# A change to a kernel

A Trainium2 kernel in raw Bass for eight cores. Each change is traced through the code before it is run; then its result is given, and at the end why.

## The inputs

From the reference program:

~~~python
kernel_name = 'mk_prb_d1_jaxref_2048_1448e3'
def setup_inputs(seed: int = 0):
    np.random.seed(seed)
    _w = jnp.asarray
    def _L0_attn_setup():
        import jax, jax.numpy as jnp
        import numpy as np
        B, T, D, S = (8, 4096, 2048, 64)
        key = jax.random.key(seed)
        ks = jax.random.split(key, 7)
        sd_in = 1.0 / np.sqrt(D)
        sd_s = 1.0 / np.sqrt(S)
        x = jax.random.normal(ks[0], (B, T, D), jnp.float32)
        Wa = jax.random.uniform(ks[1], (S, D), jnp.float32, -sd_in, sd_in)
        ba = jax.random.uniform(ks[2], (S,), jnp.float32, -sd_in, sd_in)
        Wb = jax.random.uniform(ks[3], (S, D), jnp.float32, -sd_in, sd_in)
        bb = jax.random.uniform(ks[4], (S,), jnp.float32, -sd_in, sd_in)
        Wout = jax.random.uniform(ks[5], (D, S), jnp.float32, -sd_s, sd_s)
        bout = jax.random.uniform(ks[6], (D,), jnp.float32, -sd_s, sd_s)
        return {'x': x, 'Wa': Wa, 'ba': ba, 'Wb': Wb, 'bb': bb, 'Wout': Wout, 'bout': bout}
    _L0_attn_in = _L0_attn_setup()
    def _L0_ffn_setup():
        import jax, jax.numpy as jnp
        import numpy as np
        B, S, D_IN, D_OUT = (4, 2048, 2048, 2048)
        EPS = 1e-10
        key = jax.random.key(seed)
        kx, kw, kb = jax.random.split(key, 3)
        x = jax.random.normal(kx, (B, S, D_IN), dtype=jnp.float32)
        weight = jax.random.normal(kw, (D_OUT, D_IN), dtype=jnp.float32) * 0.02
        bias = jax.random.normal(kb, (D_OUT,), dtype=jnp.float32) * 0.02
        return {'x': x, 'weight': weight, 'bias': bias}
    _L0_ffn_in = _L0_ffn_setup()
    _d = {
        "L0_attn_x": _L0_attn_in["x"],
        "L0_attn_Wa": _L0_attn_in["Wa"],
        "L0_attn_ba": _L0_attn_in["ba"],
        "L0_attn_Wb": _L0_attn_in["Wb"],
        "L0_attn_bb": _L0_attn_in["bb"],
        "L0_attn_Wout": _L0_attn_in["Wout"],
        "L0_attn_bout": _L0_attn_in["bout"],
        "L0_ffn_weight": _L0_ffn_in["weight"],
        "L0_ffn_bias": _L0_ffn_in["bias"],
    }
    _x0 = _d["L0_attn_x"]
    _d["L0_attn_x"] = jax.random.normal(jax.random.fold_in(jax.random.key(seed), 1), (8, 4096, 2048), dtype=_x0.dtype)
    del _x0
    return _d
~~~

## The kernel

This version passes the check below. Parts that the changes do not touch are left out, as marked.

~~~python
import numpy as np
from contextlib import ExitStack
import concourse.bass as bass
import concourse.mybir as mybir
from concourse.bass_utils import run_bass_kernel_spmd
F32 = mybir.dt.float32
BF16 = mybir.dt.bfloat16
F16 = mybir.dt.float16
F8 = mybir.dt.float8e4
I32 = mybir.dt.int32
I16 = mybir.dt.int16
AF = mybir.ActivationFunctionType
OP = mybir.AluOpType
AX = mybir.AxisListType
T, D, S = 4096, 2048, 64
TT = 128
NT = T // TT
NCH = D // 128
NQ = 4
QW = D // NQ
NBANK = 6
# ... lines 22 to 28 stand in the diff
EPS_LN = 1e-5
ABS_ACT = [c for c in range(NCH - 1) if c % 2 == 0]
ABS_DVE = [c for c in range(NCH - 1) if c % 2 == 1]
N_AA = len(ABS_ACT) + 2
N_AD = len(ABS_DVE) + 2
RND_DVE = [0, 4, 8, 12, 15]
RND_ACT = [c for c in range(NCH) if c not in RND_DVE]
PIECES = [(0, HD), (HD, D)]
NPC = len(PIECES)
PLAIN = ([(1, 2)] + [(0, q) for q in range(NQ)] + [(1, 0), (1, 1), (1, 3)]
         + [(2, q) for q in range(NQ)] + [(3, 2), (3, 3), (3, 0), (3, 1)])
# ... lines 40 to 70 stand in the diff
def normed(t, half):
    return POS[t] + 1 if t < TURNED else TURNED + 2 * (POS[t] - TURNED) + half + 1
def build():
    nc = bass.Bass("TRN2", target_bir_lowering=False)
    x_d = nc.dram_tensor("x", [T, D], F32, kind="ExternalInput").ap()
    wt_d = nc.dram_tensor("wt", [D - 128, D], F32, kind="ExternalInput").ap()
    wl_d = nc.dram_tensor("wl", [2 * 128, HD], F32, kind="ExternalInput").ap()
    wab_d = nc.dram_tensor("wab", [128, NCH * 128], F32, kind="ExternalInput").ap()
    bab_d = nc.dram_tensor("bab", [128, 1], F32, kind="ExternalInput").ap()
    wo_d = nc.dram_tensor("wo", [S, D], F32, kind="ExternalInput").ap()
    bo_d = nc.dram_tensor("bo", [1, D], F32, kind="ExternalInput").ap()
    bi_d = nc.dram_tensor("bi", [1, D], F32, kind="ExternalInput").ap()
    idn_d = nc.dram_tensor("idn", [128, 128], F16, kind="ExternalInput").ap()
    y_d = nc.dram_tensor("y", [T, D], F32, kind="ExternalOutput").ap()
    with ExitStack() as est:
        e = est.enter_context
        def sb(name, shape, dt):
            return e(nc.sbuf_tensor(name, shape, dt))
        def sem(name):
            return e(nc.semaphore(name))
# ... lines 91 to 97 stand in the diff
        wo1 = sb("wo1", [128, QW], BF16)
        sa = sb("sa", [64, 2 * TT], F32)
        sb0 = sb("sb0", [64, 2 * TT], F32)
        hs = sb("hs", [64, 2 * TT], F32)
        h_in = sb("h_in", [64, 1], F32)
        bab = sb("bab_s", [128, 1], F32)
        sidn = sb("sidn", [128, 128], F16)
        ones = sb("ones", [128, 128], F32)
        acc = sb("acc", [128, N_AA + N_AD + 1], F32)
        scl = sb("scl", [128, 1], F32)
        inv = sb("inv", [128, 1], F32)
        ninv = sb("ninv", [128, 1], F32)
# ... lines 110 to 122 left out
        s_x = [sem(f"s_x{i}") for i in range(NSX)]
        s_st = [sem(f"s_st{i}") for i in range(NSX)]
        s_w = [sem(f"s_w{c}") for c in range(NCH)]
        s_wl = sem("s_wl")
        s_idn = sem("s_idn")
        s_bab = sem("s_bab")
        s_bo = sem("s_bo")
        s_bi = sem("s_bi")
        s_wabl = sem("s_wabl")
        s_wol = sem("s_wol")
        s_wo2 = sem("s_wo2")
        s_brow = sem("s_brow")
        s_ms = sem("s_ms")
        s_aa = sem("s_aa")
        s_ad = sem("s_ad")
        s_sum = sem("s_sum")
        s_inv = sem("s_inv")
        s_hrow = sem("s_hrow")
# ... lines 141 to 147 stand in the diff
        s_mv = sem("s_mv")
        s_stats = sem("s_stats")
        s_xnb = sem("s_xnb")
        s_tr = sem("s_tr")
        s_xnT = sem("s_xnT")
        s_dt = [sem(f"s_dt{h}") for h in range(2)]
        s_ab = sem("s_ab")
        s_tanh = sem("s_tanh")
        s_scan = sem("s_scan")
        s_hsb = sem("s_hsb")
        s_unit = sem("s_unit")
        s_ev = sem("s_ev")
        s_v = sem("s_v")
        block = e(nc.Block())
        ptr = pt[:, :].bitcast(F16)
        def wslot(c):
            return wbuf[:, c * D:(c + 1) * D]
        wh = wbuf[:, :].bitcast(F16)
        def wpart(c, lo, hi):
            return wh[:, 2 * D * c + lo:2 * D * c + hi]
# ... lines 168 to 175 stand in the diff
            return wpair(slot, lo, lo + QW // 2).bitcast(F8) if n == 2 else \
                wpart(slot, lo, lo + QW // 2).bitcast(F8)
        def sin(i):
            return wpart(HC + i - 1, QW, HD)
        wint = xnT[:, 3 * D:4 * D].bitcast(I16)
# ... lines 181 to 187 stand in the diff
            if b == NBANK:
                return pt[:, :]
            return pu[:, b * QW:(b + 1) * QW]
        def sfac(n, i):
            c = {1: 0, 2: 1, 3: 2, 4: 3 + n % 2}[i]
            return wpart(c, HD, D)
# ... lines 194 to 238 stand in the diff
        TAILB = 3
        @block.sync
        def _(sync):
# ... lines 242 to 255 stand in the diff
                        out=xT(t, half * HD, (half + 1) * HD).rearrange(
                            "p (c w) -> p c w", c=HC),
                        in_=xnb[:, half, :]).then_inc(s_dt[half], 16)
            load(0)
            load(1)
            for c in range(NCH - 1):
# ... lines 262 to 264 left out
            c = NCH - 1
            sync.dma_start(out=wbuf[:, c * D:c * D + HD],
                           in_=wl_d[0:128, :]).then_inc(s_w[c], 16)
            sync.dma_start(out=wbuf[:, c * D + HD:(c + 1) * D],
                           in_=wl_d[128:256, :]).then_inc(s_wl, 16)
            sync.wait_ge(s_w[c], 16)
            sync.wait_ge(s_wl, 16)
            load(2)
            load(3)
# ... lines 274 to 285 stand in the diff
            for p in range(2, NP):
                m = p + 2
                a, b = 2 * p, 2 * p + 1
# ... lines 289 to 308 stand in the diff
                    if p + 1 < NP:
                        store(a, HD, D, done(p, "R"))
                    else:
                        store(a, HD, HD + QW, done(p, "R", 0))
                        store(a, HD + QW, HD + QW + QW // 2, done(p, "R"))
                        store(a, HD + QW + QW // 2, D, done(p, "R") + 1)
            for i in range(NSX):
                tiles = len(range(i, NT, NSX))
                more = 32 if i == (NT - 2) % NSX else 0
                sync.wait_ge(s_st[i], 32 * tiles + more)
        @block.scalar
        def _(scalar):
            scalar.dma_start(out=sidn[:, :], in_=idn_d[:, :]).then_inc(s_idn, 16)
            scalar.dma_start(out=xs(4)[64:65, :], in_=bo_d[:, :]).then_inc(s_bo, 16)
            scalar.dma_start(out=xs(5)[64:65, :], in_=bi_d[:, :]).then_inc(s_bi, 16)
            def norm(t):
                scalar.wait_ge(s_stats, POS[t] + 1 if t >= TURNED or t in (2, 3) else
                               t // 2 * 2 + 2)
                if t == 3:
                    scalar.wait_ge(s_tern, NCH + NPC - 1)
                elif 4 <= t < TURNED:
                    scalar.wait_ge(s_unit, last_use(t - 4))
                i = t % 4
                if t < TURNED:
                    scalar.activation(xT(t), xs(t), AF.Identity, bias=nmr[:, i:i + 1],
# ... lines 334 to 345 stand in the diff
                scalar.wait_ge(s_xnb, normed(t, 1))
                i = t % 4
                scalar.activation(xs(t), xs(t), AF.Identity, bias=nmr[:, i:i + 1],
                                  scale=p1r[:, i:i + 1]).then_inc(s_v, 1)
            def evict_T(t, half):
                scalar.wait_ge(s_tr, 2 * POS[t] + half + 1)
                scalar.copy(xT(t, half * HD, (half + 1) * HD), ptr
                            ).then_inc(s_xnT, 1)
            def gates(n):
# ... lines 355 to 357 left out
                scalar.activation(sa[:, :], pab[0:64, 0:2 * TT], AF.Tanh,
                                  bias=bab[0:64, :])
                scalar.activation(sb0[:, :], pab[64:128, 0:2 * TT], AF.Tanh,
# ... lines 361 to 369 stand in the diff
                                      AF.Identity, bias=0.0, scale=inv[0:64, :])
                    scalar.activation(hD[64:128, i * TT:(i + 1) * TT], hs[:, TT:2 * TT],
                                      AF.Identity, bias=0.0, scale=ninv[0:64, :])
                    half = slice(64 * i, 64 * (i + 1))
                    scalar.activation(hD[half, 2 * TT:3 * TT], hs[:, 0:TT], AF.Identity,
                                      bias=0.0, scale=(inv, ninv)[i][0:64, :])
                scalar.activation(hA[0:64, 2 * i * TT:2 * (i + 1) * TT], hs[:, :],
                                  AF.Identity, bias=0.0, scale=inv[0:64, :]
                                  ).then_inc(s_hsb, 1)
            def absum(c, i, lo, hi):
                scalar.wait_ge(s_w[c], 16)
                if hi > HD and lo > 0:
# ... lines 382 to 438 left out
        def _(vector):
# ... lines 440 to 442 left out
            def stats(t):
                vector.wait_ge(s_x[t % NSX], 16 * (t // NSX + 1))
                lo = (t % 2) * 24
                for q in range(4):
                    vector.bn_stats(bst[:, lo + 6 * q:lo + 6 * q + 6],
                                    xs(t, 512 * q, 512 * (q + 1)))
                vector.drain()
                i = 2 * (t % 4)
                vector.bn_aggr(mv[:, i:i + 2], bst[:, lo:lo + 24]).then_inc(s_mv, 1)
            def scan(n):
                vector.wait_ge(s_tanh, n + 1)
                if n >= 1:
                    vector.wait_ge(s_hsb, n)
                vector.tensor_tensor_scan(hs[:, :], sa[:, :], sb0[:, :], h_in[:, 0:1],
                                          OP.mult, OP.add).then_inc(s_scan, 1)
                vector.drain()
                vector.tensor_copy(h_in[:, 0:1], hs[:, 2 * TT - 1:2 * TT])
            def add_to(out, b):
                vector.scalar_tensor_tensor(out, bank(b), scl[:, :], out,
                                            OP.mult, OP.add).then_inc(s_ev, 1)
            def plain(u):
                t, q = PLAIN[u]
                vector.wait_ge(s_v, POS[t] + 1)
                vector.wait_ge(s_unit, u + 1)
                add_to(xs(t, q * QW, (q + 1) * QW), PBANK[u])
            def take(p, k):
                t, lo = target(p, k)
                b = unit_bank(p, k)
                vector.wait_ge(s_v, POS[t] + 1)
# ... lines 472 to 474 left out
                vector.wait_ge(s_unit, unit_no(p, k))
                add_to(xs(t, lo, lo + QW), b)
                if tail(p, k):
                    vector.wait_ge(s_ev, unit_no(p, k))
                    vector.wait_ge(s_unit, unit_no(p, k) + 1)
                    out = xs(t, lo + QW // 2, lo + QW)
                    vector.scalar_tensor_tensor(
                        out, bank(TAILB)[:, QW // 2:QW], scl[:, :], out,
                        OP.mult, OP.add).then_inc(s_ev, 1)
            def absum(c, i, lo, hi):
# ... lines 485 to 487 left out
                vector.tensor_reduce(acc[:, N_AA + i:N_AA + i + 1],
                                     wbuf[:, c * D + lo:c * D + hi], axis=AX.X,
                                     op=OP.add, apply_absolute_value=True
                                     ).then_inc(s_ad, 1)
            def ternary(c):
                of = wint if c in RND_DVE else wslot(c).bitcast(I16)[:, 0:D]
                if c in RND_DVE:
                    vector.wait_ge(s_rnv, RND_DVE.index(c) + NPC)
                else:
                    vector.wait_ge(s_rnd, RND_ACT.index(c) + 1)
                vector.tensor_scalar(wpart(c, 0, D), of, -1.0, 1.0,
                                     OP.max, OP.min).then_inc(s_tern, 1)
            def rounded(c):
# ... lines 501 to 537 stand in the diff
                a, b = 2 * n, 2 * n + 1
                if n < TURNED // 2:
                    vector.wait_ge(s_xnT, 4 * n + 4)
                else:
                    for half in range(2):
                        vector.wait_ge(s_dt[half], 16 * (2 * n + 2 - TURNED))
                vector.tensor_tensor(sfac(n, 1), xT(b, 0, HD), xT(b, HD, D), OP.add
                                     ).then_inc(s_S, 1)
                vector.tensor_tensor(sfac(n, 3), xT(a, 0, HD), xT(b, 0, HD), OP.subtract
                                     ).then_inc(s_S, 1)
            def s2(n):
                vector.wait_ge(s_S, 4 * (n - 2) + 2)
                vector.tensor_tensor(sfac(n, 2), sfac(n, 1), xT(2 * n, 0, HD),
                                     OP.subtract).then_inc(s_S, 1)
            def s4(n):
                vector.wait_ge(s_S, 4 * (n - 2) + 3)
                vector.tensor_tensor(sfac(n, 4), xT(2 * n, HD, D), sfac(n, 2),
                                     OP.subtract).then_inc(s_S, 1)
# ... lines 556 to 559 left out
            vector.tensor_tensor(wocv[64:65, :], xs(4)[64:65, :], xs(5)[64:65, :],
                                 OP.add).then_inc(s_brow, 1)
# ... lines 562 to 570 left out
            for i, (lo, hi) in enumerate(PIECES):
                vector.tensor_scalar(wint[:, lo:hi], wslot(0)[:, lo:hi],
                                     inv[:, :], None, OP.mult).then_inc(s_rnv, 1)
                vector.wait_ge(s_rnv, i + 1)
                vector.tensor_scalar(wpart(0, lo, hi), wint[:, lo:hi],
                                     -1.0, 1.0, OP.max, OP.min).then_inc(s_tern, 1)
            for c in range(NCH):
                if c > 0:
                    ternary(c)
                if c == 5:
                    stats(2)
                elif c == 8:
                    stats(3)
                elif c == 13:
                    scan(0)
                elif c == 9:
                    vector.tensor_scalar(ninv[:, :], inv[:, :], -1.0, None, OP.mult
                                         ).then_inc(s_inv, 1)
                if c + 2 in RND_DVE:
                    rounded(c + 2)
            stats(4)
            stats(5)
# ... lines 593 to 600 stand in the diff
            plain(8)
            plain(9)
            stats(ORD[6])
            t3(4)
# ... lines 605 to 619 stand in the diff
            plain(15)
            scan(2)
            for p in range(2, NP):
# ... lines 623 to 663 stand in the diff
            used = {}
            def turn(t, half):
                if half == 0:
                    tensor.wait_ge(s_xnb, POS[t] + 1)
                if POS[t] > 0 or half > 0:
                    tensor.wait_ge(s_xnT, 2 * POS[t] + half)
                if t == 2 and half == 0:
                    tensor.wait_ge(s_ev, 1)
                for c in range(8):
                    lo = half * HD + 128 * c
                    ins = tensor.transpose(ptr[:, 128 * c:128 * (c + 1)],
                                           xT(t, lo, lo + 128), sidn[:, :])
                ins.then_inc(s_tr, 1)
            def gate(n):
                if n < TURNED // 2:
                    tensor.wait_ge(s_xnT, 4 * n + 4)
                else:
                    for half in range(2):
                        tensor.wait_ge(s_dt[half], 16 * (2 * n + 2 - TURNED))
# ... lines 683 to 702 left out
            def plain_mix(u):
                t, q = PLAIN[u]
                tensor.wait_ge(s_hsb, t // 2 + 1)
                tensor.matmul(bank(PBANK[u]), hA[:, (t % 4) * TT:(t % 4 + 1) * TT],
                              wocv[:, q * QW:(q + 1) * QW], start=False, stop=True
                              ).then_inc(s_unit, 1)
            def plain(u):
                plain_part(u, 0, NCH)
                plain_mix(u)
            def products(p, lname, rname, h, out, lo, hi, start):
                for c in range(QC if rname[0] in "bt" else HC):
                    ins = tensor.matmul(out[:, lo:hi], left(p, lname, c),
                                        right(rname, c, h)[:, lo:hi],
                                        start=(start and c == 0), stop=False,
                                        skip_group_check=True)
# ... lines 718 to 728 stand in the diff
                else:
                    if p == 2:
                        tensor.wait_ge(s_wo2, 64)
                    at = i if kind == "hd" else 2
                    lhs = hD[:, at * TT:(at + 1) * TT]
                    rhs = wo2[:, h * QW + lo:h * QW + hi] if kind == "hd" else \
                        wo1[:, lo:hi]
                return tensor.matmul(out[:, lo:hi], lhs, rhs, start=False, stop=True,
                                     skip_group_check=True)
            def unit(p, k):
                name, h = units(p)[k]
                lname, rname, kind, _, _ = (INNER if name in INNER else OUTER)[name]
                b = unit_bank(p, k)
# ... lines 742 to 757 stand in the diff
                        products(p, lname, rname, h, bank(at), lo, lo + QW // 2,
                                 at == TAILB)
                        state(p, kind, h, bank(at), lo, lo + QW // 2
                              ).then_inc(s_unit, 1)
                    return
                ins = products(p, lname, rname, h, bank(b), 0, QW, fresh)
                if kind is not None:
                    ins = state(p, kind, h, bank(b), 0, QW)
                ins.then_inc(s_unit, 1)
            tensor.wait_ge(s_idn, 16)
            turn(0, 0)
# ... lines 769 to 777 left out
            tensor.wait_ge(s_w[NCH - 2], 16)
            busy(5)
            tensor.wait_ge(s_w[NCH - 1], 16)
# ... lines 781 to 788 left out
            for c in range(NCH):
                if c == 0:
                    tensor.wait_ge(s_tern, 1)
                    for u in (1, 2, 5, 6):
                        plain_part(u, 0, 1)
                    tensor.wait_ge(s_tern, 2)
                    for u in (3, 4, 0):
                        plain_part(u, 0, 1)
                else:
                    tensor.wait_ge(s_tern, c + NPC)
# ... lines 799 to 822 left out
            turn(4, 0)
            plain(11)
            turn(4, 1)
            plain(12)
            turn(5, 0)
            plain(13)
            turn(5, 1)
            plain(14)
            gate(2)
            plain(15)
            for p in range(2, NP):
# ... lines 834 to 840 stand in the diff
            g.memset(magic[:, :], MAGIC)
            g.memset(two_i[:, :], 2)
            def chain(first, last):
                k = last - first + 1
                i = first % 4
                both = mv[:, 2 * i:2 * (i + k)].rearrange("p (t s) -> p s t", s=2)
                r = yr[:, i:i + k]
                u, m, h = uu[:, 0:k], msq[:, 0:k], shi[:, 0:k]
                g.wait_ge(s_mv, POS[last] + 1)
                if last >= 4:
                    g.wait_ge(s_xnb, normed(last - 4, 1))
                    g.wait_ge(s_v, POS[last - 4] + 1)
                g.drain()
                g.tensor_scalar(u, both[:, 1, :], EPS_LN, None, OP.add)
                g.drain()
                g.tensor_tensor(h, u.bitcast(I32), two_i[:, 0:k], OP.divide)
                g.drain()
                g.tensor_tensor(r.bitcast(I32), magic[:, 0:k], h, OP.subtract)
                g.tensor_scalar(u, u, -0.5, None, OP.mult)
                cols = [slice(c, c + 1) for c in range(k)]
                for _i in range(3):
                    g.drain()
                    for c in cols:
                        g.tensor_scalar(m[:, c], r[:, c], r[:, c], u[:, c],
                                        OP.mult, OP.mult)
                    g.drain()
                    for c in cols:
                        g.tensor_scalar(r[:, c], m[:, c], 1.5, r[:, c],
                                        OP.add, OP.mult)
                g.drain()
                for c in cols:
                    g.tensor_scalar(nmr[:, i + c.start:i + c.stop], both[:, 0, c], -1.0,
# ... lines 873 to 878 stand in the diff
            g.dma_start(out=bab[:, :], in_=bab_d[:, :]).then_inc(s_bab, 16)
            g.dma_start(out=wocv[0:64, :], in_=wo_d[:, :]).then_inc(s_wol, 16)
            g.wait_ge(s_inv, 1)
            for i in range(4):
# ... lines 883 to 915 stand in the diff
           L0_attn_Wout, L0_attn_bout, L0_ffn_weight, L0_ffn_bias):
    f32 = np.float32
    x = np.ascontiguousarray(np.asarray(L0_attn_x, dtype=f32))
    wab = np.concatenate([np.asarray(L0_attn_Wa, dtype=f32),
                          np.asarray(L0_attn_Wb, dtype=f32)], axis=0)
    wab = np.ascontiguousarray(wab.reshape(128, NCH, 128).transpose(2, 1, 0)
                               ).reshape(128, NCH * 128)
# ... lines 923 to 939 left out
    return out.astype(np.float32, copy=False)
~~~

## The check

Each version is built for the chip and then run in the instruction-level simulator with its race detector on. The run must end, and the outputs must be finite and agree with the reference within bounds. A version can fail by a data race, a semaphore race, a deadlock, NaN or inf, wrong values, a read of memory that it has not written, or a refusal by the build. The simulator fills memory that was never written with NaN and refuses most reads of bytes that still belong to an earlier tile. The race detector takes semaphore waits and drains, with what follows from them, as order. Queue order serves between TensorE's matmuls and transposes, except in the row-tile case below; on another engine it does not order a compute instruction's write after an earlier compute instruction's read, whatever the distance. It also counts as data races, when nothing orders them, two engines on one PSUM bank and 32-partition quadrant, reads included; two matmuls from different row tiles of one tiling mode into one bank and quadrant; and two Pool instructions in which different Q7 cores both read or both write the same 16 partitions, the cores being counted from each operand's start partition. A wait on an engine's compute instruction covers its earlier compute instructions. Most reads of SBUF or PSUM bytes last written under another tensor's name are refused, padding included.

## Change 1, to the kernel above

~~~diff
--- before.py
+++ after.py
@@ -22,7 +22,8 @@
 NP = NT // 2
 HD = D // 2
 HC = NCH // 2
-NSX = 6
+NSX = 8
+NSB = 6
 MAGIC = 0x5F3759DF
 INV_WN = 1.0 / (D * D)
 EPS_W = 1e-10
@@ -40,31 +41,40 @@
 NPL = len(PLAIN)
 NFIRST = 7
 PBANK = [6] + [i % NBANK for i in range(NPL - 1)]
-OUTER = {"P1": ("A11", "B11", None, 0, 0), "V3": ("S3", "T3", None, 1, 1),
-         "U2": ("S2", "T2", None, 1, 0), "U1": ("S1", "T1", "hb_r", 1, 1),
-         "W": ("A22", "T4", "hb_l", 1, 0), "R": ("S4", "B22", "hd", 0, 1)}
+OUTER = {"P1": ("A11", "B11", None, 0, 0), "Z": ("A12", "B21", "ha_l", 0, 0),
+         "V3": ("S3", "T3", None, 1, 1), "U2": ("S2", "T2", None, 1, 0),
+         "U1": ("S1", "T1", "hb_r", 1, 1), "W": ("A22", "T4", "hb_l", 1, 0),
+         "R": ("S4", "B22", "hd", 0, 1)}
 INNER = {"zP": ("E1", "b11", None, 0, 0), "zZ": ("E2", "b21", "e_0", 0, 0),
          "z3": ("s3", "t3", None, 1, 1), "z2": ("s2", "t2", None, 1, 0),
          "z4": ("F2", "t4", "o_0", 1, 0), "z1": ("s1", "t1", "o_1", 1, 1),
          "zR": ("s4", "b22", "d_1", 0, 1)}
 INNER_BANK = {"zP": 6, "z2": 6, "z1": 6, "zR": 6, "zZ": 4, "z3": 5, "z4": 5}
-EVEN = [("P1", 0), ("P1", 1), ("zP", 0), ("V3", 0), ("V3", 1), ("zZ", 0), ("U2", 0),
-        ("U2", 1), ("z3", 0), ("z2", 0), ("U1", 0), ("U1", 1), ("z4", 0), ("W", 0),
-        ("W", 1), ("z1", 0), ("R", 0), ("R", 1), ("zR", 0)]
-ODD = [("P1", 0), ("P1", 1), ("V3", 0), ("V3", 1), ("U2", 0), ("U2", 1), ("W", 0),
-       ("W", 1), ("U1", 0), ("U1", 1), ("R", 0), ("R", 1)]
+def halves(*names):
+    return [(name, h) for name in names for h in range(1 if name[0] == "z" else 2)]
+FIRST = 4
+ALONE = halves("P1", "Z", "U2", "V3", "U1", "W", "R")
+EVEN = halves("P1", "V3", "zP", "W", "zZ", "U2", "z3", "U1", "z2", "R", "z4")
+ODD = halves("P1", "V3", "z1", "W", "zR", "U2", "U1", "R")
 QC = HC // 2
 def units(p):
+    if p < FIRST:
+        return ALONE
     return EVEN if p % 2 == 0 else ODD
+START = {p: NPL + sum(len(units(q)) for q in range(2, p)) for p in range(2, NP + 1)}
 def unit_no(p, k):
-    return NPL + (len(EVEN) + len(ODD)) * (p // 2 - 1) + (p % 2) * len(EVEN) + k + 1
+    return START[p] + k + 1
 def done(p, name, h=1):
     return unit_no(p, units(p).index((name, h)))
 def last_use(t):
     if t < 4:
         return 1 + max(i for i, (tt, _) in enumerate(PLAIN) if tt == t)
     p = t // 2
-    return done(p, "W" if t % 2 or p % 2 == 0 else "P1")
+    if t % 2:
+        return done(p, "W")
+    if p < FIRST:
+        return done(p, "Z")
+    return done(p, "P1") if p % 2 else done(p, "zZ", 0)
 ORD = list(range(8)) + [t for n in range(4, NP) for t in (2 * n + 1, 2 * n)]
 POS = {t: i for i, t in enumerate(ORD)}
 TURNED = 6
@@ -91,7 +101,7 @@
         wbuf = sb("wbuf", [128, NCH * D], F32)
         wab = sb("wab_s", [128, NCH * 128], BF16)
         wocv = sb("wocv", [65, D], BF16)
-        sx = sb("sx", [128, NSX * D], F32)
+        sx = sb("sx", [128, NSB * D], F32)
         xnT = sb("xnT", [128, 4 * D], F16)
         hA = sb("hA", [65, 4 * TT], BF16)
         hD = sb("hD", [128, 3 * TT], BF16)
@@ -141,7 +151,7 @@
         s_rnd = sem("s_rnd")
         s_rnv = sem("s_rnv")
         s_tern = sem("s_tern")
-        s_T = sem("s_T")
+        s_T = {i: sem(f"s_T{i}") for i in (1, 2, 3, 4)}
         s_S = sem("s_S")
         s_t = sem("s_t")
         s_s = sem("s_s")
@@ -168,8 +178,9 @@
         def wpair(c, lo, hi):
             return wh[:, 2 * D * c:2 * D * (c + 2)].rearrange(
                 "p (c w) -> p c w", c=2)[:, :, lo:hi]
-        def t4f(c):
-            return wpart(HC + c, D + HD, D + HD + QW).bitcast(F8)
+        def tout(i, c):
+            lo = D + (QW if i == 2 else HD if i == 4 else 0)
+            return wpart(c + (HC if i == 4 else 0), lo, lo + QW).bitcast(F8)
         def tin(i, c, n=1):
             slot = HC + c + (0 if i in (1, 3) else QC)
             lo = D + HD + QW + (0 if i in (1, 2) else QW // 2)
@@ -181,7 +192,19 @@
         wo2 = wpart(5, HD, D).bitcast(BF16)
         xnb = wpair(6, HD, D)
         def xs(t, lo=0, hi=D):
-            return sx[:, (t % NSX) * D + lo:(t % NSX) * D + hi]
+            i = t % NSX
+            if i < NSB:
+                return sx[:, i * D + lo:i * D + hi]
+            c, at = (i - NSB) * NQ + lo // QW, lo % QW + D - QW
+            if hi - lo <= QW:
+                return wbuf[:, c * D + at:c * D + at + hi - lo]
+            n = (hi - lo) // QW
+            return wbuf[:, c * D:(c + n) * D].rearrange("p (q w) -> p q w", w=D
+                                                        )[:, :, D - QW:D]
+        def like(ap, t, lo, hi):
+            if t % NSX < NSB or hi - lo <= QW:
+                return ap
+            return ap.rearrange("p (q w) -> p q w", w=QW)
         def xT(t, lo=0, hi=D):
             return xnT[:, (t % 4) * D + lo:(t % 4) * D + hi]
         def bank(b):
@@ -194,45 +217,47 @@
         def left(p, name, c):
             if name == "A11":
                 return xT(2 * p, 128 * c, 128 * (c + 1))
+            if name == "A12":
+                return xT(2 * p, HD + 128 * c, HD + 128 * (c + 1))
             if name == "A22":
                 return xT(2 * p + 1, HD + 128 * c, HD + 128 * (c + 1))
             if name[0] in "EF":
                 lo = HD + (QW if name[1] == "2" else 0) + 128 * c
-                return xT(2 * p if name[0] == "E" else 2 * p + 2, lo, lo + 128)
+                return xT(4 * (p // 2) + (0 if name[0] == "E" else 2), lo, lo + 128)
             if name[0] == "s":
                 return sin(int(name[1]))[:, 128 * c:128 * (c + 1)]
             return sfac(p, int(name[1]))[:, 128 * c:128 * (c + 1)]
         def right(name, c, h):
-            if name == "T4":
-                return t4f(c)[:, h * QW:(h + 1) * QW]
+            if name in ("T1", "T2", "T4"):
+                return tout(int(name[1]), c)[:, h * QW:(h + 1) * QW]
             if name[0] == "t":
                 return tin(int(name[1]), c)
             if name[0] == "b":
                 return wpart(HC + c + (QC if name[1] == "2" else 0),
                              QW if name[2] == "2" else 0, HD if name[2] == "2" else QW)
-            slot, lo = {"B11": (0, 0), "B22": (HC, HD), "T1": (0, D),
-                        "T2": (0, D + HD), "T3": (HC, D)}[name]
+            slot, lo = {"B11": (0, 0), "B21": (HC, 0), "B22": (HC, HD),
+                        "T3": (HC, D)}[name]
             return wpart(slot + c, lo + h * QW, lo + (h + 1) * QW)
         def unit_bank(p, k):
             name, h = units(p)[k]
             if name in INNER:
                 return INNER_BANK[name]
+            if name == "Z":
+                return (4, 0)[p % 2] + h
             return 2 + h if name in ("V3", "W") else (0, 4)[p % 2] + h
         def target(p, k):
             name, h = units(p)[k]
             if name in INNER:
                 odd, q = INNER[name][3:]
-                return 2 * (p + odd), q * QW
+                return 2 * (p // 2 * 2 + odd), q * QW
             tile, half = OUTER[name][3:]
             return 2 * p + tile, half * HD + h * QW
         def before(p, k):
-            new = range(unit_no(p // 2 * 2, 0), unit_no(p, k))
-            mine = [n for n in new if target(*whose(n)) == target(p, k)]
+            here = [(p, j) for j in range(k)]
+            if p >= FIRST and p % 2:
+                here = [(p - 1, j) for j in range(len(EVEN))] + here
+            mine = [unit_no(*u) for u in here if target(*u) == target(p, k)]
             return mine[-1] if mine else None
-        def whose(n):
-            q, k = divmod(n - NPL - 1, len(EVEN) + len(ODD))
-            odd = k >= len(EVEN)
-            return 2 * q + 2 + odd, k - len(EVEN) * odd
         LAST = len(ODD) - 1
         def tail(p, k):
             return p == NP - 1 and k == LAST
@@ -242,14 +267,17 @@
             def load(t):
                 if t >= NSX:
                     sync.wait_ge(s_st[t % NSX], 32 * (t // NSX))
-                sync.dma_start(out=xs(t), in_=x_d[TT * t:TT * (t + 1), :]
+                sync.dma_start(out=xs(t), in_=like(x_d[TT * t:TT * (t + 1), :], t, 0, D)
                                ).then_inc(s_x[t % NSX], 16)
             def store(t, lo, hi, evicted, inc=16):
                 sync.wait_ge(s_ev, evicted)
-                sync.dma_start(out=y_d[TT * t:TT * (t + 1), lo:hi], in_=xs(t, lo, hi)
+                sync.dma_start(out=like(y_d[TT * t:TT * (t + 1), lo:hi], t, lo, hi),
+                               in_=xs(t, lo, hi)
                                ).then_inc(s_st[t % NSX], 16)
             def turn(t):
                 sync.wait_ge(s_unit, last_use(t - 4))
+                if t % 2 == 0 and t - 4 >= 2 * FIRST and t % 4 == 0:
+                    sync.wait_ge(s_s, 4 * ((t - 4) // 4 - FIRST // 2 + 1))
                 for half in range(2):
                     sync.wait_ge(s_xnb, normed(t, half))
                     sync.dma_start_transpose(
@@ -274,12 +302,12 @@
             sync.wait_ge(s_brow, 1)
             load(4)
             load(5)
+            sync.wait_ge(s_tern, HC - 1 + NPC)
+            load(6)
+            load(7)
             for t in range(4):
                 store(t, 0, HD, last_use(t))
                 store(t, HD, D, last_use(t))
-                if t == 1:
-                    load(6)
-                    load(7)
                 if t == 2:
                     turn(6)
             turn(7)
@@ -289,20 +317,27 @@
                 if m < NP:
                     load(2 * m + 1)
                     load(2 * m)
-                if p % 2 == 0:
+                if p < FIRST:
+                    store(a, 0, HD, done(p, "Z"))
                     store(b, HD, D, done(p, "U1"))
+                    turn(2 * m + 1)
+                    store(b, 0, HD, done(p, "W"))
+                    turn(2 * m)
+                    store(a, HD, D, done(p, "R"))
+                elif p % 2 == 0:
                     if m < NP:
                         turn(2 * m + 1)
-                    store(b, 0, HD, done(p, "W"))
+                    store(b, 0, HD, done(p, "U2"))
+                    store(b, HD, D, done(p, "U1"))
                     if m < NP:
                         turn(2 * m)
                     store(a, HD, D, done(p, "R"))
-                    store(a, 0, HD, done(p, "zR", 0))
                 else:
-                    store(a, 0, HD, done(p, "P1"))
+                    store(a, 0, HD, done(p, "z1", 0))
+                    store(a - 2, 0, HD, done(p, "zR", 0))
                     if m < NP:
                         turn(2 * m + 1)
-                    store(b, 0, HD, done(p, "W"))
+                    store(b, 0, HD, done(p, "U2"))
                     store(b, HD, D, done(p, "U1"))
                     if m < NP:
                         turn(2 * m)
@@ -334,12 +369,14 @@
                                       scale=yr[:, i:i + 1]).then_inc(s_xnb, 1)
                     return
                 if POS[t] == TURNED:
-                    scalar.wait_ge(s_T, 8)
+                    scalar.wait_ge(s_T[1], HC)
+                    scalar.wait_ge(s_T[3], HC // 2)
                     scalar.wait_ge(s_unit, 14)
                 for half in range(2):
                     if POS[t] > TURNED:
                         scalar.wait_ge(s_dt[half], 16 * (POS[t] - TURNED))
-                    scalar.activation(xnb[:, half, :], xs(t, half * HD, (half + 1) * HD),
+                    scalar.activation(like(xnb[:, half, :], t, 0, HD),
+                                      xs(t, half * HD, (half + 1) * HD),
                                       AF.Identity, bias=nmr[:, i:i + 1],
                                       scale=yr[:, i:i + 1]).then_inc(s_xnb, 1)
             def resid(t):
@@ -361,9 +398,12 @@
                                   bias=bab[64:128, :]).then_inc(s_tanh, 1)
             def states(n):
                 scalar.wait_ge(s_scan, n + 1)
-                if n >= 2:
-                    scalar.wait_ge(s_unit, 8 * (n - 1) if n < 4 else
-                                   unit_no(n - 1, 0) - 1)
+                if 2 <= n < 4:
+                    scalar.wait_ge(s_unit, 8 * (n - 1))
+                elif n > FIRST and n % 2 == 0:
+                    scalar.wait_ge(s_unit, done(n - 1, "zR", 0))
+                elif n >= 4:
+                    scalar.wait_ge(s_unit, START[n - 1])
                 i = n % 2
                 if n >= 2:
                     scalar.activation(hD[0:64, i * TT:(i + 1) * TT], hs[:, 0:TT],
@@ -501,37 +541,31 @@
                 vector.wait_ge(s_tern, RND_DVE[RND_DVE.index(c) - 1] + NPC)
                 vector.tensor_scalar(wint, wslot(c), inv[:, :], None,
                                      OP.mult).then_inc(s_rnv, 1)
-            def t1(c):
-                vector.tensor_tensor(wpair(c, D, D + HD), wpair(c, HD, D),
-                                     wpair(c, 0, HD), OP.subtract).then_inc(s_T, 1)
             def t3(c):
                 vector.tensor_tensor(wpair(HC + c, D, D + HD), wpair(HC + c, HD, D),
-                                     wpair(c, HD, D), OP.subtract).then_inc(s_T, 1)
-            def t2(c):
-                vector.tensor_tensor(wpair(c, D + HD, 2 * D), wpair(HC + c, D, D + HD),
-                                     wpair(c, 0, HD), OP.add).then_inc(s_T, 1)
+                                     wpair(c, HD, D), OP.subtract).then_inc(s_T[3], 1)
             def t4(c):
-                vector.tensor_tensor(t4f(c), wpart(HC + c, 0, HD),
-                                     wpart(c, D + HD, 2 * D), OP.subtract,
-                                     saturate=False).then_inc(s_T, 1)
+                vector.wait_ge(s_T[2], c + 1)
+                vector.tensor_tensor(tout(4, c), wpart(HC + c, 0, HD), tout(2, c),
+                                     OP.subtract, saturate=False).then_inc(s_T[4], 1)
             def z13(p):
                 e, f = xT(2 * p, HD, D), xT(2 * p + 2, HD, D)
                 for half in range(2):
                     if 2 * p + 2 >= TURNED:
                         vector.wait_ge(s_dt[half], 16 * (2 * p + 4 - TURNED))
-                if p == 2:
+                if p == FIRST:
                     vector.wait_ge(s_t, 8)
-                    vector.wait_ge(s_T, 16)
+                    vector.wait_ge(s_T[4], HC)
                 vector.tensor_tensor(sin(3), e[:, 0:QW], f[:, 0:QW], OP.subtract
                                      ).then_inc(s_s, 1)
                 vector.tensor_tensor(sin(1), f[:, 0:QW], f[:, QW:HD], OP.add
                                      ).then_inc(s_s, 1)
             def z2(p):
-                vector.wait_ge(s_s, 4 * (p // 2 - 1) + 2)
+                vector.wait_ge(s_s, 4 * (p // 2 - FIRST // 2) + 2)
                 vector.tensor_tensor(sin(2), sin(1), xT(2 * p, HD, HD + QW), OP.subtract
                                      ).then_inc(s_s, 1)
             def z4(p):
-                vector.wait_ge(s_s, 4 * (p // 2 - 1) + 3)
+                vector.wait_ge(s_s, 4 * (p // 2 - FIRST // 2) + 3)
                 vector.tensor_tensor(sin(4), xT(2 * p, HD + QW, D), sin(2), OP.subtract
                                      ).then_inc(s_s, 1)
             def s13(n):
@@ -593,8 +627,6 @@
             for u in range(NFIRST):
                 plain(u)
             plain(7)
-            for c in range(0, HC, 2):
-                t1(c)
             scan(1)
             t3(0)
             t3(2)
@@ -605,15 +637,10 @@
             t3(6)
             plain(10)
             stats(ORD[7])
-            plain(11)
-            vector.wait_ge(s_T, 8)
-            t2(0)
-            t2(2)
-            plain(12)
-            plain(13)
-            t2(4)
-            t2(6)
-            plain(14)
+            for u in range(11, 15):
+                plain(u)
+            vector.wait_ge(s_T[1], HC)
+            vector.wait_ge(s_T[3], HC // 2)
             s13(2)
             s2(2)
             s4(2)
@@ -623,41 +650,46 @@
                 n, m = p + 1, p + 2
                 for k, (name, h) in enumerate(units(p)):
                     take(p, k)
-                    if p % 2 == 0:
-                        if p == 2 and k in (2, 3, 4, 6):
-                            vector.wait_ge(s_T, 12)
-                            c = 2 * (2, 3, 4, 6).index(k)
-                            t4(c)
-                            t4(c + 1)
-                        if k == 4:
+                    if p < FIRST:
+                        if p == 2 and k in (0, 1, 2, 3):
+                            t4(2 * k)
+                            t4(2 * k + 1)
+                        if k == 5:
+                            stats(2 * m + 1)
+                        elif k == 7:
+                            stats(2 * m)
+                        elif k == 8:
+                            scan(n)
+                        elif k == 9:
+                            s13(n)
+                        elif k == 10:
+                            s2(n)
+                        elif k == 11:
+                            s4(n)
+                        continue
+                    if (name, h) == ("V3", 1):
+                        if m < NP:
+                            stats(2 * m + 1)
+                        if p % 2 == 0:
                             z13(p)
-                        elif k == 5:
+                    elif (name, h) == ("W", 0):
+                        if p % 2 == 0:
                             z2(p)
-                        elif k == 6:
                             z4(p)
-                        elif k == 7:
+                    elif (name, h) == ("W", 1):
+                        if n < NP:
                             scan(n)
-                        elif k == 8 and m < NP:
-                            stats(2 * m + 1)
-                        elif k == 10 and m < NP:
+                    elif name in ("zZ", "zR"):
+                        if m < NP:
                             stats(2 * m)
-                        elif k == 11:
+                    elif (name, h) == ("U1", 1):
+                        if n < NP:
                             s13(n)
-                        elif k == 13:
+                    elif name == "z2" or (name, h) == ("R", 0) and p % 2:
+                        if n < NP:
                             s2(n)
-                        elif k == 15:
-                            s4(n)
-                    else:
-                        if k == 5 and m < NP:
-                            stats(2 * m + 1)
-                        elif k == 7 and m < NP:
-                            stats(2 * m)
-                        elif k == 8 and n < NP:
-                            scan(n)
-                        elif k == 9 and n < NP:
-                            s13(n)
-                        elif k == 10 and n < NP:
-                            s2(n)
+                    elif (name, h) == ("R", 1):
+                        if n < NP:
                             s4(n)
         @block.tensor
         def _(tensor):
@@ -718,11 +750,14 @@
                 return ins
             def state(p, kind, h, out, lo, hi):
                 i = p % 2
-                col = {"hb_l": h * QW, "hb_r": HD + h * QW, "e_0": 0, "o_0": 0,
+                col = {"hb_l": h * QW, "hb_r": HD + h * QW, "ha_l": h * QW,
+                       "e_0": 0, "o_0": 0,
                        "o_1": QW}
-                tile = {"hb_l": 2 * i + 1, "hb_r": 2 * i + 1, "e_0": 0, "o_0": 2,
+                tile = {"hb_l": 2 * i + 1, "hb_r": 2 * i + 1, "ha_l": 2 * i,
+                        "e_0": 0, "o_0": 2,
                         "o_1": 2}
-                tensor.wait_ge(s_hsb, p + 2 if kind[0] in "od" else p + 1)
+                tensor.wait_ge(s_hsb, p // 2 * 2 + 2 if kind in ("o_0", "o_1", "d_1")
+                               else p + 1)
                 if kind in col:
                     lhs = hA[:, tile[kind] * TT:(tile[kind] + 1) * TT]
                     rhs = wocv[:, col[kind] + lo:col[kind] + hi]
@@ -742,16 +777,16 @@
                 tensor.wait_ge(s_ev, used[b])
                 used[b] = unit_no(p, k)
                 if p == 2 and rname[0] == "T":
-                    tensor.wait_ge(s_T, {"1": 4, "3": 8, "2": 12, "4": 20}[rname[1]])
-                if p == 2 and rname[0] == "t":
+                    tensor.wait_ge(s_T[int(rname[1])], HC // 2 if rname == "T3" else HC)
+                if p == FIRST and rname[0] == "t":
                     tensor.wait_ge(s_t, 8)
                 if lname[0] == "S":
                     tensor.wait_ge(s_S, 4 * (p - 2) + {"1": 1, "3": 2, "2": 3, "4": 4
                                                        }[lname[1]])
                 elif lname[0] == "s":
-                    tensor.wait_ge(s_s, 4 * (p // 2 - 1) + int({"3": 1, "1": 2, "2": 3,
+                    tensor.wait_ge(s_s, 4 * (p // 2 - FIRST // 2) + int({"3": 1, "1": 2, "2": 3,
                                                                "4": 4}[lname[1]]))
-                fresh = name in ("P1", "V3", "zP", "zZ", "z3")
+                fresh = name in ("P1", "Z", "V3", "zP", "zZ", "z3")
                 if tail(p, k):
                     tensor.wait_ge(s_ev, used[TAILB])
                     for lo, at in ((0, b), (QW // 2, TAILB)):
@@ -834,7 +869,7 @@
                 n = p + 1
                 for k in range(len(units(p))):
                     unit(p, k)
-                    if n < NP and k == (5 if p % 2 == 0 else 6):
+                    if n < NP and k == (6 if p < FIRST else 3):
                         gate(n)
         @block.gpsimd
         def _(g):
@@ -873,6 +908,18 @@
                                     r[:, c], OP.mult, OP.mult)
                 g.tensor_scalar(p1r[:, i:i + k], r, 1.0, None, OP.add)
                 g.drain().then_inc(s_stats, k)
+            def t1(c):
+                g.wait_ge(s_tern, c + NPC)
+                g.tensor_tensor(tout(1, c), wpart(c, HD, D), wpart(c, 0, HD),
+                                OP.subtract, saturate=False).then_inc(s_T[1], 1)
+            def t2(c):
+                g.wait_ge(s_tern, HC + c + NPC)
+                g.wait_ge(s_T[1], c + 1)
+                g.tensor_tensor(tout(2, c), wpart(HC + c, HD, D), tout(1, c),
+                                OP.subtract, saturate=False).then_inc(s_T[2], 1)
+            def tsub(i, c, x, y):
+                g.tensor_tensor(tin(i, c, 2), x, y, OP.subtract, saturate=False
+                                ).then_inc(s_t, 1)
             chain(0, 1)
             g.wait_ge(s_wl, 16)
             g.dma_start(out=wab[:, :], in_=wab_d[:, :]).then_inc(s_wabl, 16)
@@ -883,33 +930,49 @@
                 g.tensor_scalar(hA[64:65, i * TT:(i + 1) * TT], ones[64:65, :],
                                 inv[64:65, :], 1.0 / INV_WN, OP.mult, OP.mult)
             g.drain().then_inc(s_hrow, 1)
+            t1(0)
+            t1(1)
+            t1(2)
             chain(2, 2)
+            t1(3)
+            t1(4)
             chain(3, 3)
+            t1(5)
+            t1(6)
+            t1(7)
+            t2(0)
+            t2(1)
             chain(4, 5)
-            for t in ORD[TURNED:TURNED + 2]:
-                chain(t, t)
-            def tsub(i, c, x, y):
-                g.tensor_tensor(tin(i, c, 2), x, y, OP.subtract, saturate=False
-                                ).then_inc(s_t, 1)
-            for c in range(0, QC, 2):
-                if c == 0:
-                    g.wait_ge(s_tern, NCH + NPC - 1)
-                b11, b12 = wpair(HC + c, 0, QW), wpair(HC + c, QW, HD)
-                b21, b22 = wpair(HC + QC + c, 0, QW), wpair(HC + QC + c, QW, HD)
-                tsub(1, c, b12, b11)
-                tsub(3, c, b22, b12)
-                g.wait_ge(s_t, 4 * (c // 2) + 1)
-                tsub(2, c, b22, tin(1, c, 2))
-                g.wait_ge(s_t, 4 * (c // 2) + 3)
-                tsub(4, c, b21, tin(2, c, 2))
+            t2(2)
+            t2(3)
+            t2(4)
+            chain(ORD[6], ORD[6])
+            t2(5)
+            t2(6)
+            chain(ORD[7], ORD[7])
+            t2(7)
             g.wait_ge(s_unit, 14)
-            g.wait_ge(s_T, 8)
+            g.wait_ge(s_T[1], HC)
+            g.wait_ge(s_T[3], HC // 2)
             g.dma_start(out=wo2[0:64, :], in_=wo_d[:, HD:D]).then_inc(s_wo2, 16)
             g.dma_start(out=wo2[64:128, :], in_=wo_d[:, HD:D]).then_inc(s_wo2, 16)
             g.dma_start(out=wo1[0:64, :], in_=wo_d[:, QW:HD]).then_inc(s_wo2, 16)
             g.dma_start(out=wo1[64:128, :], in_=wo_d[:, QW:HD]).then_inc(s_wo2, 16)
             for t in ORD[TURNED + 2:]:
                 chain(t, t)
+                c = 2 * (POS[t] - TURNED - 2)
+                if c < QC:
+                    if c == 0:
+                        g.wait_ge(s_T[4], HC)
+                    b11, b12 = wpair(HC + c, 0, QW), wpair(HC + c, QW, HD)
+                    b21, b22 = (wpair(HC + QC + c, 0, QW),
+                                wpair(HC + QC + c, QW, HD))
+                    tsub(1, c, b12, b11)
+                    tsub(3, c, b22, b12)
+                    g.wait_ge(s_t, 4 * (c // 2) + 1)
+                    tsub(2, c, b22, tin(1, c, 2))
+                    g.wait_ge(s_t, 4 * (c // 2) + 3)
+                    tsub(4, c, b21, tin(2, c, 2))
     return nc
 _CACHE = {}
 def kernel(L0_attn_x, L0_attn_Wa, L0_attn_ba, L0_attn_Wb, L0_attn_bb,
~~~

### Trace

1. The hunks, in order.
- NSX 6→8, new NSB=6: `s_x` and `s_st` become 8 long, while `sx` keeps 6 slots.
- New `Z`, `ALONE`, `FIRST=4`, reordered `EVEN`/`ODD`, `START`, `unit_no`, `last_use`.
- `s_T` becomes four semaphores. `tout` holds T1, T2 and T4 as F8.
- `xs` puts slots 6 and 7 in `wbuf`; `like` reshapes the partner operand.
- `left`, `right`, `unit_bank`, `target` and `before` follow the new units.
- Sync: loads 6 and 7 move up, stores and turns are reordered. Scalar: guards in `norm` and `states`.
- Vector: t1 and t2 removed, t4 per chunk, new places for stats, scan, s and z work.
- Tensor: `ha_l`, waits, gate positions. Pool: t1, t2 and later `tsub`.

2. Do slots 6 and 7 overlap live bytes of `wbuf`? In fp16 units a chunk has 4096 columns. x takes fp32 `D-QW..D`, which is 3072..4096, in chunks 0-3 for slot 6 and 4-7 for slot 7. T1 takes 2048..2560 and T2 2560..3072. The ternary weights take 0..2048, with `sfac`, `wo2` and `xnb` inside 1024..2048. T4 at 3072..3584, tin from 3584 and T3 at 2048..3072 are in chunks 8-15. Disjoint.

3. Are the fp32 weights dead when load(6) writes? `sync.wait_ge(s_tern, HC - 1 + NPC)` is 9. Chunk 0 gives 2 and chunks 1..7 give 7 more, all from Vector in order. Each `ternary` follows `s_rnd` or `s_rnv`, so the rounding reads of chunks 0-7 are over. t1(c) waits `c + NPC`, the same per chunk; t2(c) waits `HC + c + NPC` for B22 and `s_T[1]` at c+1. Closed.

4. Shapes of the split tile. xs(6) is [128,4,512]. `like` gives x_d and y_d the same form; a half gives n=2, and `like(xnb[:, half, :], t, 0, HD)` matches it. `resid` has the same view on both sides. bn_stats and evictions are 512 wide, so 2-D. Tile 30 falls in slot 6: its tail pieces start at lo%QW=0 or 256 with width 256 and stay in one chunk. Lines 556-559 use xs(4) and xs(5), still in `sx`.

5. Slot reuse. p=2 loads 9 and 8 against `s_st[1]`, `s_st[0]` at 32: tiles 1 and 0 are stored. p=6 loads 17 and 16 at 64: the first half of tile 8 is stored in p=5 by `store(a - 2, 0, HD, done(p, "zR", 0))`, earlier in the same queue. At the end slot 6 has 4·32+32: tile 30 has four stores, and `(NT - 2) % NSX` is 6. Agrees.

6. Arithmetic. T2 was T3+B11 = B22-B12+B11; now B22-T1, the same. Values within ±4 are exact in F8. Pool reads SBUF only, and an F16 minus F8 into F8 is the form `tsub(2, ...)` already had. In `ALONE`, Z adds A12·B21 and `ha_l` to tile a's first half, P1 being added separately. At p=2 banks 0/1 (at p=3 banks 4/5) run P1, U2, U1, R; banks 2/3 run V3, W. That gives all four quarters, with hb_r carried from U1 into R, where hd = a-b corrects it.

7. Banks and openings. For p=2 Z has banks 4,5; for p=3 P1 has 4,5 and Z 0,1. Z is in `fresh`. In `EVEN` bank 6 runs zP, z2, then z1, zR in the odd pair; bank 5 runs z3, z4; bank 4 zZ. z4 is last of `EVEN`, and P1(5,1) waits `used[5]`, its eviction. Every unit's reuse of a bank waits `s_ev` for the last unit there. Closed.

8. Targets and stores. Inner targets use `p // 2 * 2`, so z1 at p=5 hits tile 10 and zR tile 8. Tile 10's first half receives P1, z3, z2, z4, z1; z1 is last, and the store waits it. In `EVEN` and `ODD` tile b's lower half gets W then U2, and the store waits U2. `before` joins the even pair's units for odd p, so additions to one range are ordered.

9. Are transposes over xnT early? turn(8) rewrites xT(4). s2(2) and s4(2) read it on Vector. The earlier `store(a, 0, HD, done(p, "Z"))` on the same queue waits `s_ev`, issued after s4(2). Covered. turn(12) rewrites xT(8): `s_s` ≥ 4 covers z13, z2 and z4; zZ waits bank 4's eviction at p=3 k=12, after s4(4) at k=11. turn(14) rewrites xT(10): P1(5,1) waits z4's eviction, which follows s4(5) at R; z2's `s_s` wait covers the f reads.

10. B12 overwritten early? `norm(6)`, s13(2) and the wo2 DMAs all wait `s_T[1]` at 8 and `s_T[3]` at 4 (t3 increments four times, by pairs), plus unit 14 or later, which covers the q=2,3 plain units. `sin` overwrites columns 512..1024 of chunks 8-11, which Z's B21 still needs at p=3. z13(4) runs after Vector has taken Z of p=3, and waits `s_t` 8 and `s_T[4]` 8 for the other readers. Closed.

11. sfac reuse: s13(3) at p=2 k=9 follows U1 and V3; s2 follows U2; S4 alternates chunks 3 and 4. In `EVEN` and `ODD` s13 comes at U1,1, after V3, with s2 and s4 after. The order S1, S3, S2, S4 fits the wait map.

12. States. states(4) waits START[3], all of p=2; states(5) START[4]. states(6) waits zR(5), which reads hD's third block; states(7) waits START[6]. z4 at p=4 needs `s_hsb` 6: gate(5) is after k=3, scan(5) at W,1, both ahead of z4. No cycle.

13. Does Pool's order starve anything? t1(0..2) need `s_tern` 4, before stats(2) at c=5; t1(3), t1(4) need 6, before stats(3) at c=8. t2(0), t2(1) need 11 ahead of chain(4,5), which needs the loop finished anyway. chain(6) and chain(7) need stats issued before the pair loop; t2(7) then frees t4(7) at p=2 k=3. chain(9) needs stats(9) at k=5, and `tsub` needs t4, already done. gate(3) at k=6 needs turns 6 and 7 only; gate(4) in p=3 needs turns 9 and 8, issued by W and Z of p=2. stats(9) rewrites mv only after take k=5 waited resid(5).

14. Semaphores: each `s_T[i]` has one producing engine, so a wait names a definite prefix. The scalar main program (382-438) and `used` setup are left out; nothing printed conflicts with them.

15. Weighing: no fault followed from the printed lines. The riskiest new access is load(6) and load(7) into `wbuf`, closed by `sync.wait_ge(s_tern, HC - 1 + NPC)`; next is turn(8), closed by the preceding store's `s_ev` wait. The remaining doubt is a deadlock or race through the unseen scalar order. Forecast: the version should pass.

Verdict before the run: it passes the check (chance of passing: 80 in 100).

### Result

The version passed the check. It also gave the right result on a Trainium2 chip.

## Why change 1 passed

A near version failed with a data race:

~~~text
RaceCondition: Single-core race (core 0)
WRITE(sx) without proper synchronization with prior op READ(sx) that updates s_st2 to 48, but this WRITE only waited on s_st2 >= 32. The prior op is SDMA packets on HWDGE queue of SP (qSPDynamicHW) engines 0,1,2,3,4,5,6,7,8,9,10,11,12,13,14,15 (#68 on engine 0).
Prior Instruction I-171 :  SP DMACopy out=[dt.float32@y_set+2621440:[[2048, 128], [1, 1024]]] in=[dt.float32@sx_set+4096:[[12288, 128], [1, 1024]]] queue=qSPDynamicHW mode=Copy oob_is_err=True cce_op=AluOpType.bypass single_packet=False ant_dge_precooked=True  update:S[s_st2]+=16
[cut]
~~~

From that version to this one:

~~~diff
--- before.py
+++ after.py
@@ -334,5 +334,5 @@
                     store(a, HD, D, done(p, "R"))
                 else:
-                    store(a, 0, HD, done(p, "P1"))
+                    store(a, 0, HD, done(p, "z1", 0))
                     store(a - 2, 0, HD, done(p, "zR", 0))
                     if m < NP:
~~~

The easiest place to break is the store of an odd pair's tile a. Before the change `z1` and `zR` stood in `EVEN`, so nothing followed `P1` into that tile's first half, and `done(p, "P1")` was right. Now `ODD = halves("P1", "V3", "z1", "W", "zR", ...)`. `z1` at p=5 targets tile 2·(4+1)=10, columns 512..1024, at k=4, after `P1` at k=0 and 1.

The near version kept `done(p, "P1")`. Its message fits. `y_set+2621440` is row 1280, tile 10, and `sx_set+4096` is slot 2, first half. That store lifts `s_st2` from tile 2's 32 to 48. The racing write knew only of 32, the count `load(10)` waited for. The printed part of the message does not name that write. By the code it is Vector's `add_to` for `z1`, the only addition to tile 10's first half after those for `P1`; the next load into the slot, `load(18)`, waits for 64. Nothing orders it after the store's read. If the store reads first, y also lacks `z1`'s product (not run).

`store(a, 0, HD, done(p, "z1", 0))` waits on `s_ev` for the last addition, so the read follows the write. That a Vector write needs a wait to be ordered after an earlier DMA's read comes from the check's rules and the message.

Tile 8's first half is held back in the same way until `zR`, by `store(a - 2, 0, HD, done(p, "zR", 0))`.

The trace in hindsight. Step 8 decided it: tile 10's first half ends with `z1`, "and the store waits it", exactly the line that the near version lacked. Step 15 ranked load(6) and load(7) as riskiest and turn(8) next instead, though step 3's reason for the loads and step 9's for turn(8) hold.

False: step 4, "evictions are 512 wide": the second tail eviction, `lo + QW // 2` to `lo + QW`, is 256 wide. Step 13, "issued by W and Z of p=2": turn(8) also stands behind `store(b, 0, HD, done(p, "W"))`, so W gates both turns, and turn(9) also stands behind the `U1` store. Step 4 also places the use of `xs(4)` and `xs(5)` at lines 556-559; those lines are left out, and the use is printed just after them. None of these changes the outcome.

Step 14 left the unseen scalar program open; the pass settles that for the simulator, and the chip run gave the right result.

To carry over. When accumulating units move between the orders of two paired passes, recompute for each output range which unit adds to it last, and check that its store waits for that unit's eviction.
